# Transformer layers with attention, feed-forward, routed experts and token selection

A Trainium2 kernel in raw Bass, and a series of changes to it. Each change is traced through the code, then its result is given.

The kernel carries eight batches of 256 tokens through 24 attention items (cross, self and a second cross layer), a feed-forward stage, top-two routing to seven experts, and a final stage on selected tokens. Each engine's instruction stream is built by `side_by_side`, which merges generator programs in the order of the position numbers they yield, so a position fixes only the order within one engine. Between engines, order comes from the named semaphores: a DMA adds 16 on completion, a compute step adds 1. Residuals stay in `xres` and `hres`, the stacked operands `qst`, `kst` and `vext` rotate through `NSET` = 3 sets, and one PSUM tensor is cut into `S_PS`, `T_PS`, `PV_PS` and the three banks of `G`. Matrix operands are split into high and low parts to keep precision.

## The inputs

The reference program's inputs, by name, type and shape:

~~~text
x: float32 [8, 256, 256]
ctx_1024: float32 [8, 256, 256]
mask_Bx1x1xS2_ff0: float32 [8, 1, 1, 256]
L0_xattn_cq_w: float32 [256, 256]
L0_xattn_cq_b: float32 [256]
L0_xattn_ck_w: float32 [256, 256]
L0_xattn_ck_b: float32 [256]
L0_xattn_cv_w: float32 [256, 256]
L0_xattn_cv_b: float32 [256]
L0_xattn_co_w: float32 [256, 256]
L0_xattn_co_b: float32 [256]
L0_xattn_co_g: float32 [256]
L0_xattn_co_be: float32 [256]
L0_xattn_sq_w: float32 [256, 256]
L0_xattn_sq_b: float32 [256]
L0_xattn_sk_w: float32 [256, 256]
L0_xattn_sk_b: float32 [256]
L0_xattn_sv_w: float32 [256, 256]
L0_xattn_sv_b: float32 [256]
L0_xattn_so_w: float32 [256, 256]
L0_xattn_so_b: float32 [256]
L0_xattn_so_g: float32 [256]
L0_xattn_so_be: float32 [256]
L0_xattn_fi_w: float32 [256, 1024]
L0_xattn_fi_b: float32 [1024]
L0_xattn_fo_w: float32 [1024, 256]
L0_xattn_fo_b: float32 [256]
L0_xattn_fo_g: float32 [256]
L0_xattn_fo_be: float32 [256]
L0_ffn_router_w: float32 [8, 256]
L0_ffn_router_b: float32 [8]
L0_ffn_experts_inter: float32 [7, 256, 1024]
L0_ffn_experts_out: float32 [7, 1024, 256]
L1_xattn_W_q: float32 [256, 256]
L1_xattn_b_q: float32 [256]
L1_xattn_W_k: float32 [256, 256]
L1_xattn_b_k: float32 [256]
L1_xattn_W_v: float32 [256, 256]
L1_xattn_b_v: float32 [256]
L1_xattn_W_o: float32 [256, 256]
L1_xattn_b_o: float32 [256]
L1_ffn_w_router: float32 [256]
L1_ffn_W1: float32 [256, 1024]
L1_ffn_b1: float32 [1024]
L1_ffn_W2: float32 [1024, 256]
L1_ffn_b2: float32 [256]
~~~

## The kernel

This version passes the check below. Parts that the changes do not touch are left out, as marked.

~~~python
from contextlib import ExitStack
import concourse.bass as bass
import numpy as np
from concourse import mybir
F32 = mybir.dt.float32
F32R = mybir.dt.float32r
U32 = mybir.dt.uint32
ACT = mybir.ActivationFunctionType
ALU = mybir.AluOpType
AX = mybir.AxisListType
P = 128
B, S, D, H = 8, 256, 256, 16
DH = D // H
NT = B * S // P
TB = S // P
KD = D // P
HG = H // 2
F = 1024
KF = F // P
NE = 7
CAP = B * S // 8
K_SELECT = S // 2
EPS = 1e-5
QSCALE = float(1.0 / np.sqrt(DH))
MASK_ROW = 3 * DH
MAX_ROW = MASK_ROW + 2
SROWS = MASK_ROW + 2
NA = 2 * B
NSET = 3
STEP, F_STEP, E_STEP, M_STEP = 8, 6, 7, 5
T_F0 = STEP * (NA + 1) + 6.5
T_E0 = T_F0 + F_STEP * (B - 1) + 23.5
T_C0 = T_E0 + E_STEP * NE + 21
T_M0 = T_C0 + STEP * (B - 1) + 18.5
(R_CV, R_CO, R_CG, R_CBE, R_SV, R_SO, R_SG, R_SBE, R_FO, R_FG, R_FBE) = range(11)
(R_LV, R_LO, R_B2, R_RT) = range(4)
SEMS = '''x_ld0 x_ld1 w_ld0 w_ld1 w_ld2 w_ld3 wraw_ld0 wraw_ld1 w_lo_s rowsF_ld rowsC_ld small_ld rowsA_ld mw_ld mask_in mask_out mask_zero zero_out
    ctx_ld ctx_hi_s x_ld2 x_ld3 mask_ld0 mask_ld1 mask_ld2 stk_k0 stk_k1 stk_k2 stk_q0 stk_q1 stk_q2 stk_m0 stk_m1 stk_m2
    ident_s zeros_s init_d init_p vext_s cols_s mask_s w0_hi w0_lo rw_done consts_s
    xn_var xn_ready h_ready ctx_ready hT_ps hT_hi_s hT_ready q_ps q_hi_s q_split k_ps k_hi_s k_split v_ps v_ready
    s_ps s_max mT_ps m_row st_ps exp_done pv_ps o_ev oT_ps o_norm aT_ps aT_hi_s aT_ready op_ps res_s ln_var resb_ready
    fT_ps fT_hi_s fT_ready fc1_ps gelu hid_hi hid_ready fc2_ps fres_s f_var f_sc f_nrm f_norm x_add f_var2 f_sc2 fh_ready
    lT_ps lT_hi_s lT_ready log_ps lg_done rt_e rt_exp rt_m cum_ps rt_idx scat
    ew_ld0 ew_ld1 ew_ld2 ew_ld3 xe_ld0 xe_ld1 xT_ps xT_s efc1_ps erelu efc2_ps y_ready st_y0 st_y1 kst_one
    gat_ld0 gat_ld1 gat_ld2 gat_ld3 comb_a comb_s xh_s score_s spread_s srow_ps onehot sel_ps selT_s ohT_ps ohT_s sig_t
    mfc1_ps mgelu mfc2_ps proc_s upd_ps x_out st_out dchain pchain'''.split()
class Chain:
    def __init__(self, eng, sem):
        self.eng, self.sem, self.n = eng, sem, 0
    def __call__(self, ins):
        self.n += 1
        ins.then_inc(self.sem, 1)
        self.eng.wait_ge(self.sem, self.n)
def side_by_side(*programs):
    waiting = [(next(p), n, p) for n, p in enumerate(programs)]
    while waiting:
        step, n, p = min(waiting, key=lambda w: w[:2])
        waiting.remove((step, n, p))
        try:
            waiting.append((next(p), n, p))
        except StopIteration:
            pass
def build(nc, x, ctxT, mask, wA, colA, rowA, fi, fo, fib, rw, rb, ein, eout, wC, colC, rowC, w1, w2, b1, out):
    moe_in = nc.dram_tensor("moe_in", [NE * CAP, D], F32, kind="Internal").ap()
    moe_out = nc.dram_tensor("moe_out", [NE * CAP + 1, D], F32, kind="Internal").ap()
    mask_dram = nc.dram_tensor("mask_dram", [B + 1, 2, HG, S], F32, kind="Internal").ap()
# ... lines 67 to 69 left out
    def sb(name, shape, dt=F32):
        return scope[-1].enter_context(nc.sbuf_tensor(name, shape, dt))
    def sem(name):
        return scope[0].enter_context(nc.semaphore(name))
    with scope[0] as root:
        ps = root.enter_context(nc.psum_tensor("ps", [P, 8 * 512], F32))
        S_PS, T_PS, PV_PS = ps[:, 0:1024], ps[:, 1024:2048], ps[:, 2048:2560]
        G = [ps[:, 2560 + 512 * i:3072 + 512 * i] for i in range(3)]
# ... lines 78 to 129 left out
        KS = [P, HG, S]
# ... lines 131 to 148 left out
        W = [[(hi[:, i], lo[:, i]) for i in range(4)] for hi, lo in ((w0_hi, w0_lo), (w1_hi, w1_lo), (w0_hi, w0_lo))]
# ... lines 150 to 176 left out
        def xb(n):
            return xres[:, TB * (n % B):TB * (n % B) + TB, :]
        def used(n):
            return n // NSET + 1
        ITEMS = range(3 * B)
        CROSS, SELF, SECOND = 0, 1, 2
        def layer(n):
            return n // B
# ... lines 185 to 188 left out
        def start_of(n):
            return STEP * n if n < NA else T_C0 + STEP * (n - NA)
        def k_bank(n):
            return G[0] if n else G[2]
        def score_pair(n, p):
            return T_PS if n == first_of(n) and p % 2 else S_PS
        PARTS = {"q": (q_parts[:, 0], q_parts[:, 0], q_parts[:, 1]), "k": (k_parts[:, 0], k_parts[:, 1], k_parts[:, 0])}
        def srows(n):
            return MASK_ROW if layer(n) == SECOND else SROWS
        def max_row(n):
            return MASK_ROW if layer(n) == SECOND else MAX_ROW
        def kv_start(n):
            return T_E0 + (n - NA + 5) * E_STEP if n in (NA, NA + 1) else start_of(n)
        def gbuf(f):
# ... lines 203 to 207 left out
        LT = (c_hi[1], c_lo[1])
        def ffn_start(f):
            return T_F0 + F_STEP * f
        NCHUNK = 16
        T_CHUNK = [6 + 9 * i for i in range(8)] + [STEP * B + 30 + 9 * i for i in range(4)] + [T_E0 + 5 + 3 * i for i in range(4)]
# ... lines 213 to 222 left out
        GROUPS = [(0, 4), (4, 6), (6, 7), (7, 8)]
# ... lines 224 to 227 left out
        E_BUF = [0, 3, 1, 2, 0, 3, 0]
        E_USE = [E_BUF[:e].count(E_BUF[e]) for e in range(NE)]
# ... lines 230 to 234 left out
        XE = (attn, res)
        XT = [oext[:, 2 * i:2 * i + 2, :] for i in range(2)]
        YE = [flat(vext[0][:].rearrange("p t h e -> p t (h e)"))[:, 512 * i:512 * (i + 1)] for i in range(2)]
# ... lines 238 to 243 left out
        RT = dict(wts=0, rank=128, rmask=256, tmp=384, valid=512, slotx=640, gt=768, eq=1280, pick=1792, part=1920)
        with nc.Block() as block:
            @block.sync
            def _(sp):
                def setup():
                    yield -100
                    sp.dma_start(xres[:, 0:TB, :], x_t[:, 0:TB, :]).then_inc(sm["x_ld0"], 16)
                    yield -98
                    for i in (1, 0):
                        sp.dma_start(w0_raw[i], wA[i].rearrange("(k p) n -> p k n", p=P)).then_inc(sm[f"w_ld{i}"], 16)
                    sp.dma_start(cols[:, 0:4, :], colA).then_inc(sm["cols_s"], 16)
                    sp.dma_start(cols[:, 4:6, :], colC).then_inc(sm["cols_s"], 16)
                    sp.dma_start(xres[:, TB:2 * TB, :], x_t[:, TB:2 * TB, :]).then_inc(sm["x_ld1"], 16)
                    sp.dma_start(w0_raw[2], wA[2].rearrange("(k p) n -> p k n", p=P)).then_inc(sm["w_ld2"], 16)
                    sp.dma_start(rows[:, 0:2, :], rowA[0:2].unsqueeze(0).to_broadcast([P, 2, D])).then_inc(sm["rowsA_ld"], 16)
                    sp.dma_start(w0_raw[3], wA[3].rearrange("(k p) n -> p k n", p=P)).then_inc(sm["w_ld3"], 16)
                    sp.dma_start(xres[:, 2 * TB:4 * TB, :], x_t[:, 2 * TB:4 * TB, :]).then_inc(sm["x_ld2"], 16)
                    yield -6.4
                    sp.dma_start(xres[:, 4 * TB:NT, :], x_t[:, 4 * TB:NT, :]).then_inc(sm["x_ld3"], 16)
                    yield 10.5
                    sp.dma_start(rows[:, 2:8, :], rowA[2:8].unsqueeze(0).to_broadcast([P, 6, D])).then_inc(sm["small_ld"], 16)
                    sp.dma_start(fibc[:], fib).then_inc(sm["small_ld"], 16)
                    sp.dma_start(rbr[:], rb.to_broadcast([P, 8])).then_inc(sm["small_ld"], 16)
                    sp.dma_start(rw_raw[:], rw.rearrange("(k p) n -> p k n", p=P)).then_inc(sm["small_ld"], 16)
                    sp.dma_start(b1c[:], b1).then_inc(sm["small_ld"], 16)
                    sp.wait_ge(sm["zeros_s"], 1)
                    for i in range(NE * CAP // P):
                        yield 28 + 4 * i
                        sp.dma_start(moe_in[i * P:(i + 1) * P, :], zeros[:]).then_inc(sm["zero_out"], 16)
                    sp.dma_start(moe_out[NE * CAP:NE * CAP + 1, :], zeros[0:1, :]).then_inc(sm["zero_out"], 16)
                    yield STEP * B + 32
                    sp.wait_ge(sm["h_ready"], B)
                    sp.dma_start(rows[:, R_CO:R_CBE + 1, :], rowA[R_FO:R_FBE + 1].unsqueeze(0).to_broadcast([P, 3, D])).then_inc(sm["rowsF_ld"], 16)
                    yield T_F0 + 8
                    sp.wait_ge(sm["h_ready"], NA)
                    sp.dma_start(rows[:, R_SV:R_SBE + 1, :], rowC.unsqueeze(0).to_broadcast([P, 4, D])).then_inc(sm["rowsC_ld"], 16)
                    yield T_E0 + 2
                    sp.wait_ge(sm["fc1_ps"], KF // 2 * B)
                    sp.dma_start(m1w[:], w1.rearrange("(k p) n -> p k n", p=P)).then_inc(sm["mw_ld"], 16)
                    sp.dma_start(m2w[:], w2.rearrange("(k p) n -> p k n", p=P)).then_inc(sm["mw_ld"], 16)
                def weights():
                    for i in range(NCHUNK):
                        yield T_CHUNK[i] - (8 if i < 12 else 3)
                        if i >= 2:
                            sp.wait_ge(sm["w_lo_s"], i - 1)
                        src = chunk(i)[0]
                        dst = wraw[i % 2][:] if 4 <= i < 8 else wraw[i % 2][:].rearrange("p (a n) -> p a n", a=KD)
                        sp.dma_start(dst, src).then_inc(sm[f"wraw_ld{i % 2}"], 16)
                def context(n):
                    yield kv_start(n) - 20 if n else -99
                    done = n if n < B else n - B
                    if done:
                        sp.wait_ge(sm["ctx_ready"], done)
                    sp.dma_start(ctx_raw[:], ctxT[n % B].rearrange("(k p) s -> p k s", p=P)).then_inc(sm["ctx_ld"], 16)
                def stack(n, which):
                    j = n % NSET
                    dst = qst[j] if which == "q" else kst[j]
                    for s in range(2):
                        for c in range(3):
                            sp.dma_start(dst[64 * s + DH * c:64 * s + DH * (c + 1), :, :].bitcast(F32), PARTS[which][c][:, s, :].bitcast(F32)).then_inc(sm[f"stk_{which}{j}"], 16)
                def stack_k(n):
                    j = n % NSET
                    yield kv_start(n) - 5 if n else -9
                    if n >= NA + NSET or NSET <= n < NA:
                        sp.wait_ge(sm["st_ps"], HG * (n - NSET + 1))
                    elif n >= NA:
                        sp.wait_ge(sm["kst_one"], n - NA + 1)
                    elif n:
                        sp.wait_ge(sm["init_p"], 2 * n)
                    else:
                        sp.wait_ge(sm["init_d"], 2)
                    sp.wait_ge(sm["k_split"], n + 1)
                    stack(n, "k")
                    if n < B + NSET:
                        if n < B:
                            sp.wait_ge(sm["mask_out"], 32)
                        else:
                            sp.wait_ge(sm["mask_zero"], 16)
                        src = mask_dram[n] if n < B else mask_dram[B]
                        for s in range(2):
                            sp.dma_start(kst[j][64 * s + MASK_ROW:64 * s + MASK_ROW + 2, :, :].bitcast(F32), src).then_inc(sm[f"mask_ld{j}"], 16)
                def stack_q(n):
                    j, t0 = n % NSET, start_of(n)
                    yield t0 - 6.5
                    sp.wait_ge(sm["q_split"], n + 1)
                    if n >= NA + NSET or NSET <= n < NA:
                        sp.wait_ge(sm["st_ps"], HG * (n - NSET + 1))
                    elif n >= NA:
                        sp.wait_ge(sm["kst_one"], n - NA + 1)
                    elif n:
                        sp.wait_ge(sm["init_p"], 2 * n)
                    else:
                        sp.wait_ge(sm["init_d"], 2)
                    stack(n, "q")
                    yield t0 + 9.3
                    sp.wait_ge(sm["m_row"], n + 1)
                    for s in range(2):
                        r = 64 * s + max_row(n)
                        sp.dma_start(qst[j][r:r + 1, :, :].bitcast(F32), m_hi[HG * s:HG * (s + 1), :].bitcast(F32)).then_inc(sm[f"stk_m{j}"], 16)
# ... lines 343 to 355 left out
                def expert_tokens(e):
                    yield expert_start(e) - (4 if e < 2 else 8)
                    if e == 0:
                        sp.wait_ge(sm["scat"], 16 * 2 * NT)
                        sp.wait_ge(sm["x_add"], B)
                    if e >= 2:
# ... lines 362 to 375 left out
                sp.wait_ge(sm["st_out"], 16 * B)
                sp.wait_ge(sm["zero_out"], 16 * (NE * CAP // P + 1))
            @block.tensor
            def _(pe):
                def source(n):
                    return (hT_hi, hT_lo) if layer(n) == SELF else (c_hi[n % 2], c_lo[n % 2])
                def queries(n):
                    t0 = start_of(n)
                    yield t0 - 12
                    if n == 0:
                        pe.wait_ge(sm["ident_s"], 2)
                    if n == NA:
                        pe.wait_ge(sm["k_split"], n + 2)
                    elif n in (1, NA + 1):
                        pe.wait_ge(sm["q_split"], n)
                    elif n:
                        pe.wait_ge(sm["k_split"], n)
                    if layer(n) == SELF:
                        pe.wait_ge(sm["h_ready"], n - B + 1)
                    else:
                        pe.wait_ge(sm["xn_ready"], n + 1 if n < B else n - B + 1)
                    pe_transpose(pe, G[0], hb(n)).then_inc(sm["hT_ps"], 1)
                    yield t0 - 10
                    pe.wait_ge(sm["hT_ready"], n + 1)
                    if n == 0:
                        pe.wait_ge(sm["w0_lo"], 2)
                    elif n == B:
                        pe.wait_ge(sm["w_lo_s"], 4)
                    pe_project_T(pe, G[0], W[layer(n)][0], (hT_hi, hT_lo)).then_inc(sm["q_ps"], 1)
                def keys_values(n):
# ... lines 406 to 409 left out
                    elif n == NA + 1:
                        pe.wait_ge(sm["k_split"], n)
                    elif n and n != NA:
                        pe.wait_ge(sm["q_split"], n + 1)
# ... lines 414 to 417 left out
                    elif n == NA:
                        pe.wait_ge(sm["w_lo_s"], NCHUNK)
                    pe_project_T(pe, k_bank(n), W[layer(n)][1], source(n)).then_inc(sm["k_ps"], 1)
                    yield t0 - 4.7
# ... lines 422 to 431 left out
                def attention(n):
# ... lines 433 to 455 left out
                    if n >= last_item - 2:
                        if n == NA - 1:
                            pe.wait_ge(sm["fT_ready"], 1)
                        else:
                            pe.wait_ge(sm["k_split"], last_item)
                    for t in range(TB):
                        last = pe.transpose(G[0][0:H, t * P:(t + 1) * P], nmax[n % 2][:, t].rearrange("p s g -> p (s g)"), ident[:])
# ... lines 463 to 512 left out
                def ffn(f):
# ... lines 514 to 522 left out
                    for i, pair in enumerate((S_PS, T_PS)):
# ... lines 524 to 528 left out
                        elif i == 0:
                            pe.wait_ge(sm["w_lo_s"], 8)
                            pe.wait_ge(sm["s_max"], HG * NA)
                        else:
# ... lines 533 to 539 left out
                    for t in range(TB):
                        for k in range(KF):
                            yield t0 + 3.1 + 1.5 * t
                            if t == 0 and k % 4 == 0:
                                pe.wait_ge(sm["hid_ready"], 2 * f + k // 4 + 1)
                                if k == 0 and f == 0:
                                    pe.wait_ge(sm["w_lo_s"], 12)
                                    pe.wait_ge(sm["o_ev"], 4 * NA)
                                if k == 0 and f:
# ... lines 549 to 572 left out
                def route(g):
                    yield group_start(g) + 1.5
                    a, b = tiles_of(g)
                    masks = rt[:, RT["rmask"] + 8 * a:RT["rmask"] + 8 * b]
                    pe.wait_ge(sm["rt_m"], g + 1)
                    if g == 0:
                        pe.wait_ge(sm["consts_s"], 4)
                    n = 8 * (b - a)
                    pe.matmul(G[2][:, 0:n], tri, masks, start=True, stop=False)
                    for d in range(1, b - a):
                        pe.matmul(G[2][:, 8 * d:n], ones, masks[:, 0:n - 8 * d], start=False, stop=False)
                    pe.matmul(G[2][:, 0:n].rearrange("p (t e) -> p t e", e=8), ones, msum[:].unsqueeze(1).to_broadcast([P, b - a, 8]),
                              start=False, stop=True).then_inc(sm["cum_ps"], 1)
# ... lines 586 to 625 left out
                def mod(i):
# ... lines 627 to 653 left out
                    if i == 0:
                        pe.wait_ge(sm["mw_ld"], 32)
                        pe.wait_ge(sm["exp_done"], HG * 3 * B)
                    for m in range(KF):
# ... lines 658 to 677 left out
                    last.then_inc(sm["upd_ps"], 1)
                side_by_side(*(queries(n) for n in ITEMS), *(keys_values(n) for n in ITEMS), *(attention(n) for n in ITEMS),
                             *(ffn(f) for f in range(B)), *(route(g) for g in range(len(GROUPS))), *(expert(e) for e in range(NE)),
                             *(mod(i) for i in range(B)))
            @block.scalar
            def _(act):
                def setup():
                    yield -100
                    act.dma_start(mrow, mask).then_inc(sm["mask_in"], 16)
                    yield -96
                    act.wait_ge(sm["ctx_ld"], 16)
                    act.activation(c_hi[0][:], ctx_raw[:], ACT.Copy).then_inc(sm["ctx_hi_s"], 1)
                    for i, at in ((1, -95), (0, -94), (2, -11), (3, -3)):
                        yield at
                        act.wait_ge(sm[f"w_ld{i}"], 16)
                        act.activation(w0_hi[:, i], w0_raw[i], ACT.Copy, scale=QSCALE if i == 0 else 1.0).then_inc(sm["w0_hi"], 1)
                def mask_rows():
                    yield -93
                    act.wait_ge(sm["mask_s"], 1)
                    for c in range(2):
                        act.dma_start(mask_dram[0:B, c], mhl[:, c, :].bitcast(F32).unsqueeze(1).to_broadcast([B, HG, S])).then_inc(sm["mask_out"], 16)
                    yield -20
                    act.wait_ge(sm["zeros_s"], 1)
                    act.dma_start(mask_dram[B], zeros[0:2, :].unsqueeze(1).to_broadcast([2, HG, S])).then_inc(sm["mask_zero"], 16)
                def high(n, which, at):
                    part, col, bank = (q_parts, 2 * layer(n), G[0]) if which == "q" else (k_parts, 2 * layer(n) + 1, k_bank(n))
                    yield at
                    if n == 0 and which == "k":
                        act.wait_ge(sm["cols_s"], 35)
                    if n == NA and which == "k":
                        act.wait_ge(sm["rt_idx"], len(GROUPS))
                    act.wait_ge(sm[f"{which}_ps"], n + 1)
                    if n:
                        act.wait_ge(sm[f"stk_{which}{(n - 1) % NSET}"], 96 * used(n - 1))
                    for m in range(KD):
                        last = act.activation(part[:, 0, m, :], bank[:, m * S:(m + 1) * S], ACT.Identity, bias=cols[:, col, m:m + 1])
                    last.then_inc(sm[f"{which}_hi_s"], 1)
                def queries(n):
                    t0 = start_of(n)
                    yield t0 - 11.6
                    act.wait_ge(sm["hT_ps"], n + 1)
                    act.activation(flat(hT_hi[:]), G[0], ACT.Copy).then_inc(sm["hT_hi_s"], 1)
                    yield from high(n, "q", t0 - 9.4)
                def attention(n):
                    t0 = start_of(n)
                    for p in range(HG):
                        yield t0 + 11.6 + p
                        act.wait_ge(sm["st_ps"], HG * n + p + 1)
                        if n == NA and p < 4:
                            act.wait_ge(sm["efc2_ps"], NE)
                        if HG * n + p >= 4:
                            act.wait_ge(sm["pv_ps"], (HG * n + p - 4) // 2 + 1)
                        act.activation(probs[p % 4][:].rearrange("p i t s -> p (i t s)"), T_PS, ACT.Exp).then_inc(sm["exp_done"], 1)
                        if p in (3, 5, 7):
                            yield from evacuate(n, (p - 3) // 2)
                    yield from evacuate(n, 3)
                    yield t0 + 24
                    act.wait_ge(sm["aT_ps"], n + 1)
                    act.activation(flat(aT_hi[:]), G[1], ACT.Copy).then_inc(sm["aT_hi_s"], 1)
# ... lines 737 to 746 left out
                def ffn(f):
# ... lines 748 to 752 left out
                    for m in range(KF):
# ... lines 754 to 756 left out
                        if m == 0 and f == 0:
                            act.wait_ge(sm["small_ld"], 80)
                            act.wait_ge(sm["pv_ps"], 4 * NA)
                        if m == 0 and f >= 2:
# ... lines 761 to 776 left out
                def route(g):
                    yield group_start(g) + 0.5
                    a, b = tiles_of(g)
                    act.wait_ge(sm["rt_e"], g + 1)
                    act.activation(rt[:, RT["wts"] + 8 * a:RT["wts"] + 8 * b], rt[:, RT["tmp"] + 8 * a:RT["tmp"] + 8 * b], ACT.Exp).then_inc(sm["rt_exp"], 1)
                def expert(e):
                    t0, hidden = expert_start(e), e_hidden(e)
                    yield t0 - 1.2
                    act.wait_ge(sm["xT_ps"], e + 1)
                    if e >= 2:
                        act.wait_ge(sm["efc1_ps"], 2 * (e - 1))
                    act.activation(flat(XT[e % 2]), G[1], ACT.Copy).then_inc(sm["xT_s"], 1)
                    for i, pair in enumerate((S_PS, T_PS)):
                        yield t0 + 1.8 + 1.7 * i
                        act.wait_ge(sm["efc1_ps"], 2 * e + i + 1)
                        if e >= 2:
                            act.wait_ge(sm["efc2_ps"], e - 1)
                        elif e:
                            act.wait_ge(sm["hid_ready"], 2 * B)
                        act.activation(hidden[i], pair, ACT.Relu).then_inc(sm["erelu"], 1)
# ... lines 797 to 821 left out
            def _(gp):
                ch = Chain(gp, sm["pchain"])
                def setup():
                    yield -100
                    gp.memset(half[:], -0.5).then_inc(sm["ident_s"], 1)
                    ch(gp.memset(ident[:], 0.0))
                    gp.affine_select(out=ident[:], in_=ident[:], compare_op=ALU.not_equal, fill=1.0, base=0,
                                     pattern=[[-1, P]], channel_multiplier=1).then_inc(sm["ident_s"], 1)
                    gp.memset(zeros[:], 0.0).then_inc(sm["zeros_s"], 1)
                    gp.memset(qst[0][:].bitcast(F32), 1.0).then_inc(sm["init_d"], 1)
                    for j in range(NSET):
                        yield -14 + 8 * j
                        gp.memset(vext[j][:], 1.0).then_inc(sm["vext_s"], 1)
                        if j:
                            gp.memset(qst[j][:].bitcast(F32), 1.0).then_inc(sm["init_p"], 1)
                            gp.memset(kst[j][:].bitcast(F32), 1.0).then_inc(sm["init_p"], 1)
                    yield STEP * B + 36
                    gp.wait_ge(sm["zero_out"], 16 * (NE * CAP // P + 1))
                    gp.wait_ge(sm["mask_zero"], 16)
                    ch(gp.memset(tri, 1.0))
                    gp.affine_select(out=tri, in_=tri, compare_op=ALU.is_ge, fill=0.0, base=0, pattern=[[1, P]],
                                     channel_multiplier=-1).then_inc(sm["consts_s"], 1)
                    gp.memset(ones, 1.0).then_inc(sm["consts_s"], 1)
                    ch(gp.memset(lower[:], 1.0))
                    gp.affine_select(out=lower[:], in_=lower[:], compare_op=ALU.is_gt, fill=0.0, base=0, pattern=[[1, 8], [-1, 8]],
                                     channel_multiplier=0).then_inc(sm["consts_s"], 1)
                    gp.memset(msum[:], 0.0).then_inc(sm["consts_s"], 1)
                    gp.iota(rno[:], pattern=[[1, 2], [0, 8]], base=0, channel_multiplier=0, allow_small_or_imprecise_dtypes=True).then_inc(sm["consts_s"], 1)
                    gp.iota(ebase[:], pattern=[[CAP, 8]], base=-1 - NE * CAP, channel_multiplier=0,
                            allow_small_or_imprecise_dtypes=True).then_inc(sm["consts_s"], 1)
                    yield T_C0 + 20
                    gp.wait_ge(sm["w_lo_s"], NCHUNK)
                    ch(gp.memset(infront, 1.0))
                    gp.affine_select(out=infront, in_=infront, compare_op=ALU.is_gt, fill=0.0, base=0, pattern=[[P, TB], [-1, S]],
                                     channel_multiplier=1).then_inc(sm["consts_s"], 1)
                    gp.iota(slot_no, pattern=[[1, P]], base=0, channel_multiplier=0, allow_small_or_imprecise_dtypes=True).then_inc(sm["consts_s"], 1)
                def weights():
                    for i in range(NCHUNK):
# ... lines 860 to 869 left out
                        ch(gp.tensor_copy(hi, raw))
                        gp.tensor_tensor(lo, raw, hi.bitcast(F32), ALU.subtract).then_inc(sm["w_lo_s"], 1)
                def router_weights():
                    yield 20
                    gp.wait_ge(sm["small_ld"], 80)
                    ch(gp.tensor_copy(rw_hi[:], rw_raw[:]))
                    gp.tensor_tensor(rw_lo[:], rw_raw[:], rw_hi[:].bitcast(F32), ALU.subtract).then_inc(sm["rw_done"], 1)
                def context(n):
                    yield kv_start(n) - 15
                    i, count = n % 2, n if n < B else n - B
                    gp.wait_ge(sm["ctx_ld"], 16 * (count + 1))
                    if n == NA:
                        gp.wait_ge(sm["fc1_ps"], KF // 2 * B)
# ... lines 883 to 903 left out
                def attention(n):
                    a, t0 = layer(n), start_of(n)
                    if a != SELF:
                        yield t0 - 17
                        gp.wait_ge(sm["xn_var"], n + 1 if n < B else n - B + 1)
                        power(0)
                        last = normed(hb(n), xb(n), 0)
                        last.then_inc(sm["xn_ready"], 1)
                    yield t0 - 3
                    if a == SECOND:
                        gp.wait_ge(sm["xn_ready"], n - B + 1)
                        if n == NA:
                            gp.wait_ge(sm["rowsC_ld"], 16)
                        add_row(xb(n), R_SV + R_LO).then_inc(sm["resb_ready"], 1)
                    else:
                        if n == 0:
                            gp.wait_ge(sm["rowsA_ld"], 16)
                        elif n == B:
                            gp.wait_ge(sm["small_ld"], 80)
                        gp.wait_ge(sm["hT_ps"], n + 1)
                        add_row(hb(n), R_SO if a else R_CO).then_inc(sm["resb_ready"], 1)
                    yield t0 + 29
                    if n == 0:
                        gp.wait_ge(sm["small_ld"], 80)
                    gp.wait_ge(sm["ln_var"], n + 1)
                    power(1)
                    if a == SECOND:
                        normed(hb(n), xb(n), 1).then_inc(sm["h_ready"], 1)
                        gp.wait_ge(sm["h_ready"], n + 1)
                        gp.tensor_tensor(xb(n), xb(n), hb(n), ALU.add).then_inc(sm["xh_s"], 1)
                    else:
                        ch(normed(res, res, 1))
                        affine(hb(n), res[:], R_SG if a else R_CG, R_SBE if a else R_CBE).then_inc(sm["h_ready"], 1)
                def ffn(f):
                    t0 = ffn_start(f)
                    yield (STEP * (NA - 1) + 2.5) if f == 0 else t0 - 5
                    if f == 0:
                        gp.wait_ge(sm["rowsF_ld"], 16)
                    gp.wait_ge(sm["fT_ps"], f + 1)
                    add_row(hb(f), R_CO).then_inc(sm["resb_ready"], 1)
                    yield t0 + 7.5
                    gp.wait_ge(sm["f_var"], f + 1)
                    power(1)
                    spread_bias(1).then_inc(sm["f_sc"], 1)
                    yield t0 + 8.2
                    gp.wait_ge(sm["f_nrm"], f + 1)
                    affine(res[:], res[:], R_CG, R_CBE).then_inc(sm["f_norm"], 1)
                    yield t0 + 11
                    gp.wait_ge(sm["f_var2"], f + 1)
                    power(0)
                    spread_bias(0).then_inc(sm["f_sc2"], 1)
                def scatter(g):
                    a, b = tiles_of(g)
                    for t in range(a, b):
                        yield group_start(g) + 4 + 0.6 * (t - a)
                        if t == a:
                            gp.wait_ge(sm["rt_idx"], g + 1)
                            gp.wait_ge(sm["fh_ready"], GROUPS[g][1])
                            gp.wait_ge(sm["zero_out"], 16 * (NE * CAP // P + 1))
                        for r in range(2):
                            gp.indirect_dma_start(moe_in, bass.IndirectOffsetOnAxis(ap=slu[:, t, r:r + 1], axis=0), hres[:, t, :], None,
# ... lines 965 to 976 left out
                def mod(i):
                    yield mod_start(i) - 7
                    gp.wait_ge(sm["score_s"], i + 1)
                    if i:
                        gp.wait_ge(sm["srow_ps"], i)
                    else:
                        gp.wait_ge(sm["comb_s"], B)
                    gp.tensor_copy(spread[:], score[:, i].unsqueeze(2).to_broadcast([P, TB, P])).then_inc(sm["spread_s"], 1)
                side_by_side(setup(), weights(), router_weights(), *(context(n) for n in ITEMS if n and layer(n) != SELF), *(attention(n) for n in ITEMS),
                             *(ffn(f) for f in range(B)), *(scatter(g) for g in range(len(GROUPS))), *(gather(b) for b in range(B)),
                             *(mod(i) for i in range(B)))
            @block.vector
            def _(dve):
                ch = Chain(dve, sm["dchain"])
                def setup():
                    yield -100
                    dve.memset(kst[0][:].bitcast(F32), 1.0).then_inc(sm["init_d"], 1)
                    yield -96
                    dve.wait_ge(sm["ctx_hi_s"], 1)
                    dve.tensor_tensor(c_lo[0][:], ctx_raw[:], c_hi[0][:].bitcast(F32), ALU.subtract).then_inc(sm["ctx_ready"], 1)
                    yield -93
                    dve.wait_ge(sm["cols_s"], 32)
                    for i in (0, 2, 4):
                        dve.tensor_scalar(cols[:, i, :], cols[:, i, :], QSCALE, None, ALU.mult).then_inc(sm["cols_s"], 1)
                def mask_rows():
                    yield -94.5
                    dve.wait_ge(sm["mask_in"], 16)
                    ch(dve.tensor_scalar(mrow, mrow, -3.0e38, None, ALU.max))
                    ch(dve.tensor_copy(mhl[:, 0, :], mrow))
                    dve.tensor_tensor(mhl[:, 1, :], mrow, mhl[:, 0, :].bitcast(F32), ALU.subtract).then_inc(sm["mask_s"], 1)
                def first_weights():
                    for count, (i, at) in enumerate(((1, -95), (0, -94), (2, -10.9), (3, -3))):
                        yield at
                        dve.wait_ge(sm["w0_hi"], count + 1)
                        dve.scalar_tensor_tensor(w0_lo[:, i], w0_raw[i], QSCALE if i == 0 else 1.0, w0_hi[:, i].bitcast(F32),
                                                 ALU.mult, ALU.subtract).then_inc(sm["w0_lo"], 1)
                def second_stacks():
                    for e, j in ((2, 1), (3, 2), (6, 0)):
                        yield expert_start(e) + 8
                        dve.wait_ge(sm["efc2_ps"], e + 1)
                        dve.memset(kst[j][:].bitcast(F32), 1.0).then_inc(sm["kst_one"], 1)
                    yield T_C0 + 9
                    dve.wait_ge(sm["st_y0"], 16 * 4)
                    dve.wait_ge(sm["st_y1"], 16 * 3)
                    ch(dve.memset(vext[0][:], 1.0))
# ... lines 1022 to 1029 left out
                def low(dst_hi, dst_lo, bank):
                    return dve.tensor_tensor(flat(dst_lo[:]), bank, flat(dst_hi[:]).bitcast(F32), ALU.subtract)
                def split(n, which, at):
                    part, col, bank = (q_parts, 2 * layer(n), G[0]) if which == "q" else (k_parts, 2 * layer(n) + 1, k_bank(n))
                    yield at
                    if n == 0 and which == "k":
                        dve.wait_ge(sm["cols_s"], 35)
                    dve.wait_ge(sm[f"{which}_hi_s"], n + 1)
                    for m in range(KD):
                        last = dve.scalar_tensor_tensor(part[:, 1, m, :], bank[:, m * S:(m + 1) * S], cols[:, col, m:m + 1],
                                                        part[:, 0, m, :].bitcast(F32), ALU.add, ALU.subtract)
                    last.then_inc(sm[f"{which}_split"], 1)
                def queries(n):
                    t0 = start_of(n)
                    if layer(n) != SELF:
                        yield (-97, -25)[n] if n < 2 else t0 - 18
                        if n < 2:
                            dve.wait_ge(sm[f"x_ld{n}"], 16)
                        elif n == 2:
                            dve.wait_ge(sm["x_ld2"], 16)
                        elif n == 4:
                            dve.wait_ge(sm["x_ld3"], 16)
                        if n:
                            dve.wait_ge(sm["xn_ready"], n if n < B else n - B)
                        if layer(n) == SECOND:
                            dve.wait_ge(sm["comb_s"], n - NA + 1)
                        stats(xb(n), 0).then_inc(sm["xn_var"], 1)
                    yield t0 - 11.2
                    dve.wait_ge(sm["hT_hi_s"], n + 1)
                    low(hT_hi, hT_lo, G[0]).then_inc(sm["hT_ready"], 1)
                    yield from split(n, "q", t0 - 8.8)
                def values(n):
                    yield kv_start(n) - 4
                    j = n % NSET
                    dve.wait_ge(sm["v_ps"], n + 1)
                    if n == 0:
                        dve.wait_ge(sm["rowsA_ld"], 16)
                    if n == B:
                        dve.wait_ge(sm["small_ld"], 80)
                    if n == NA:
                        dve.wait_ge(sm["rowsC_ld"], 16)
                    if n >= NSET:
                        dve.wait_ge(sm["pv_ps"], 4 * (n - NSET + 1))
                    else:
                        dve.wait_ge(sm["vext_s"], n + 1)
                    for t in range(TB):
                        last = dve.tensor_tensor(vext[j][:, t, :, 0:DH], G[1][:, t * D:(t + 1) * D].rearrange("p (h d) -> p h d", d=DH),
                                                 rows[:, R_SV if layer(n) else R_CV, :].rearrange("p (h d) -> p h d", d=DH), ALU.add)
                    last.then_inc(sm["v_ready"], 1)
# ... lines 1079 to 1120 left out
                def ffn(f):
# ... lines 1122 to 1153 left out
                    dve.tensor_tensor(lg[:, TB * f:TB * (f + 1), :], G[2][:, 0:16].rearrange("p (t e) -> p t e", e=8),
                                      rbr[:].unsqueeze(1).to_broadcast([P, TB, 8]), ALU.add).then_inc(sm["lg_done"], 1)
                def route(g):
                    a, b = tiles_of(g)
# ... lines 1158 to 1168 left out
                    if g == 0:
                        dve.wait_ge(sm["stk_q0"], 96 * used(NA - 1))
                        dve.wait_ge(sm["stk_k0"], 96 * used(NA - 1))
                        dve.wait_ge(sm["consts_s"], 6)
                        ch(dve.memset(rt[:, RT["valid"]:RT["valid"] + 128], 0.0))
                    dve.wait_ge(sm["lg_done"], GROUPS[g][1])
                    ch(dve.tensor_reduce(red[:, a:b], lg[:, a:b, :], AX.X, ALU.max))
                    dve.tensor_tensor(tmp, lg[:, a:b, :], red[:, a:b].unsqueeze(2).to_broadcast(sh), ALU.subtract).then_inc(sm["rt_e"], 1)
                    yield group_start(g) + 1
                    dve.wait_ge(sm["rt_exp"], g + 1)
# ... lines 1179 to 1206 left out
                def expert(e):
                    yield expert_start(e) + 7.2
                    dve.wait_ge(sm["efc2_ps"], e + 1)
                    if e >= 2:
                        dve.wait_ge(sm[f"st_y{e % 2}"], 16 * (e // 2))
                    dve.tensor_copy(YE[e % 2], e_out(e)).then_inc(sm["y_ready"], 1)
                def keep(b):
                    yield T_E0 + 2 + 5 * b
                    if b == 0:
                        dve.wait_ge(sm["fh_ready"], B)
                    for t in range(TB * b, TB * b + TB):
                        last = dve.scalar_tensor_tensor(xres[:, t, :], hres[:, t, :], noop[:, t:t + 1], xres[:, t, :], ALU.mult, ALU.add)
                    ch(last)
                def combine(b):
                    yield start_of(NA + b) - 20.4
                    dve.wait_ge(sm[f"gat_ld{b % 4}"], 64 * (b // 4 + 1))
                    for r in range(2):
                        if r:
                            yield start_of(NA + b) - 19.4
                            dve.wait_ge(sm["comb_a"], b + 1)
                        for t in range(TB):
                            tile = TB * b + t
                            last = dve.scalar_tensor_tensor(xres[:, tile, :], gat[:, b % 4, t, r, :], wsel[:, tile, r:r + 1], xres[:, tile, :], ALU.mult, ALU.add)
                        last.then_inc(sm["comb_a" if r == 0 else "comb_s"], 1)
# ... lines 1231 to 1248 left out
                    yield t0 + 4.5
                    dve.wait_ge(sm["mfc2_ps"], i + 1)
                    dve.tensor_tensor(proc[:], PV_PS[:, 0:D], rows[:, R_SV + R_B2, :], ALU.add).then_inc(sm["proc_s"], 1)
                    yield t0 + 6
                    dve.wait_ge(sm["upd_ps"], i + 1)
                    dve.wait_ge(sm["xh_s"], i + 1)
                    for t in range(TB):
                        last = dve.scalar_tensor_tensor(xb(i)[:, t, :], PV_PS[:, t * D:(t + 1) * D], sig[:, i, t:t + 1], xb(i)[:, t, :], ALU.mult, ALU.add)
                    last.then_inc(sm["x_out"], 1)
                side_by_side(setup(), mask_rows(), first_weights(), second_stacks(), *(queries(n) for n in ITEMS), *(split(n, "k", kv_start(n) - 5.8 if n else -14.3) for n in ITEMS), *(values(n) for n in ITEMS),
                             *(attention(n) for n in ITEMS), *(ffn(f) for f in range(B)), *(route(g) for g in range(len(GROUPS))),
                             *(expert(e) for e in range(NE)), *(keep(b) for b in range(B)), *(combine(b) for b in range(B)), *(mod(i) for i in range(B)))
def kernel(**inputs):
    import numpy as _np
    import concourse.bacc as _bacc
    from concourse import mybir as _mybir
    from concourse.bass_utils import run_bass_kernel_spmd as _run
    g = {k: _np.asarray(v) for k, v in inputs.items()}
    def head_cols(w):
        return w.reshape(-1, 2, HG, DH).transpose(0, 1, 3, 2).reshape(w.shape)
# ... lines 1269 to 1291 left out
    for name, v in data.items():
        v = _np.ascontiguousarray(v)
        arrays[f"in_{name}"] = v
        args.append(nc.dram_tensor(f"in_{name}", v.shape, _mybir.dt.from_np(v.dtype), kind="ExternalInput").ap())
    args.append(nc.dram_tensor("out_0", (B * S, D), F32, kind="ExternalOutput").ap())
# ... lines 1297 to 1300 left out
~~~

## The check

Each version is built for the chip and then run in the instruction-level simulator with its race detector on. The run must end, and the outputs must be finite and agree with the reference within bounds. A version can fail by a data race (a PSUM bank conflict among them), a semaphore race, a deadlock, NaN or inf, wrong values, a read of memory that it has not written, or a refusal by the build. The simulator fills memory that was never written with NaN and refuses most reads of bytes that still belong to an earlier tile.

## Change 1, to the kernel above

~~~diff
--- before.py
+++ after.py
@@ -259,16 +259,16 @@
                     sp.dma_start(w0_raw[3], wA[3].rearrange("(k p) n -> p k n", p=P)).then_inc(sm["w_ld3"], 16)
                     sp.dma_start(xres[:, 2 * TB:4 * TB, :], x_t[:, 2 * TB:4 * TB, :]).then_inc(sm["x_ld2"], 16)
                     yield -6.4
-                    sp.dma_start(xres[:, 4 * TB:NT, :], x_t[:, 4 * TB:NT, :]).then_inc(sm["x_ld3"], 16)
+                    sp.dma_start(xres[:, 4 * TB:NT, :], x_t[:, 4 * TB:NT, :]).then_inc(sm["x_ld2"], 16)
                     yield 10.5
                     sp.dma_start(rows[:, 2:8, :], rowA[2:8].unsqueeze(0).to_broadcast([P, 6, D])).then_inc(sm["small_ld"], 16)
                     sp.dma_start(fibc[:], fib).then_inc(sm["small_ld"], 16)
                     sp.dma_start(rbr[:], rb.to_broadcast([P, 8])).then_inc(sm["small_ld"], 16)
                     sp.dma_start(rw_raw[:], rw.rearrange("(k p) n -> p k n", p=P)).then_inc(sm["small_ld"], 16)
                     sp.dma_start(b1c[:], b1).then_inc(sm["small_ld"], 16)
+                    yield 44
                     sp.wait_ge(sm["zeros_s"], 1)
                     for i in range(NE * CAP // P):
-                        yield 28 + 4 * i
                         sp.dma_start(moe_in[i * P:(i + 1) * P, :], zeros[:]).then_inc(sm["zero_out"], 16)
                     sp.dma_start(moe_out[NE * CAP:NE * CAP + 1, :], zeros[0:1, :]).then_inc(sm["zero_out"], 16)
                     yield STEP * B + 32
@@ -835,7 +835,7 @@
                         if j:
                             gp.memset(qst[j][:].bitcast(F32), 1.0).then_inc(sm["init_p"], 1)
                             gp.memset(kst[j][:].bitcast(F32), 1.0).then_inc(sm["init_p"], 1)
-                    yield STEP * B + 36
+                    yield STEP * B + 20
                     gp.wait_ge(sm["zero_out"], 16 * (NE * CAP // P + 1))
                     gp.wait_ge(sm["mask_zero"], 16)
                     ch(gp.memset(tri, 1.0))
~~~

The last `xres` load now increments `x_ld2` instead of `x_ld3`, the zero fills are issued together at 44, and GpSimd's constants move up to `STEP * B + 20`. Two things are to be checked: whether `x_ld2` at 16 proves that `xres[:, 2 * TB:4 * TB, :]` has landed, and whether every wait in the vector engine's `queries` names a semaphore that reaches its value.

SP loads `xres[:, 2 * TB:4 * TB, :]` in the group after `yield -98` and `xres[:, 4 * TB:NT, :]` after `yield -6.4`. Each adds 16 to `x_ld2`. The vector engine waits for 16 in `queries(2)`, at position 16 - 18 = -2. SP's nearest handshake ahead of -6.4 is `stack_q(0)` at -6.5, for `q_split` at 1, which the vector engine adds at -8.8, before its own wait at -2. Nothing therefore holds the second load back until the wait for 16 has passed.

The Trainium skill's page "DMA: Bandwidth & Descriptors" says that a DMA's 16 is counted by engines finishing independently and that completion is not FIFO per issuing engine. With both loads in flight, 16 can be made of increments from both, and `stats(xb(n), 0)` can read tiles that have not landed. This is a semaphore race on `x_ld2`.

`x_ld3` now has no increment, so the wait in `queries(4)`, at 32 - 18 = 14, could never pass. That second fault stands later in the same in-order vector queue, so the race is met first.

Verdict: it fails with a semaphore race.

Result: the version failed with a semaphore race.

~~~text
SemaphoreRace: SP (I-84) increments semaphore 120:x_ld2 from 16 to 32 and is not ordered after DVE (I-9869)'s wait for it >= 16, which can be met by SP (I-62) (incremented it to 16) and also by this update: on hardware the wait may pass after either.
~~~

## Change 2, to the kernel above

~~~diff
--- before.py
+++ after.py
@@ -35,7 +35,7 @@
 (R_CV, R_CO, R_CG, R_CBE, R_SV, R_SO, R_SG, R_SBE, R_FO, R_FG, R_FBE) = range(11)
 (R_LV, R_LO, R_B2, R_RT) = range(4)
 SEMS = '''x_ld0 x_ld1 w_ld0 w_ld1 w_ld2 w_ld3 wraw_ld0 wraw_ld1 w_lo_s rowsF_ld rowsC_ld small_ld rowsA_ld mw_ld mask_in mask_out mask_zero zero_out
-    ctx_ld ctx_hi_s x_ld2 x_ld3 mask_ld0 mask_ld1 mask_ld2 stk_k0 stk_k1 stk_k2 stk_q0 stk_q1 stk_q2 stk_m0 stk_m1 stk_m2
+    ctx_ld ctx_hi_s x_ld2 mask_ld0 mask_ld1 mask_ld2 stk_k0 stk_k1 stk_k2 stk_q0 stk_q1 stk_q2 stk_m0 stk_m1 stk_m2
     ident_s zeros_s init_d init_p vext_s cols_s mask_s w0_hi w0_lo rw_done consts_s
     xn_var xn_ready h_ready ctx_ready hT_ps hT_hi_s hT_ready q_ps q_hi_s q_split k_ps k_hi_s k_split v_ps v_ready
     s_ps s_max mT_ps m_row st_ps exp_done pv_ps o_ev oT_ps o_norm aT_ps aT_hi_s aT_ready op_ps res_s ln_var resb_ready
@@ -257,18 +257,18 @@
                     sp.dma_start(w0_raw[2], wA[2].rearrange("(k p) n -> p k n", p=P)).then_inc(sm["w_ld2"], 16)
                     sp.dma_start(rows[:, 0:2, :], rowA[0:2].unsqueeze(0).to_broadcast([P, 2, D])).then_inc(sm["rowsA_ld"], 16)
                     sp.dma_start(w0_raw[3], wA[3].rearrange("(k p) n -> p k n", p=P)).then_inc(sm["w_ld3"], 16)
+                    yield -6.4
                     sp.dma_start(xres[:, 2 * TB:4 * TB, :], x_t[:, 2 * TB:4 * TB, :]).then_inc(sm["x_ld2"], 16)
-                    yield -6.4
-                    sp.dma_start(xres[:, 4 * TB:NT, :], x_t[:, 4 * TB:NT, :]).then_inc(sm["x_ld3"], 16)
-                    yield 10.5
+                    yield 2
                     sp.dma_start(rows[:, 2:8, :], rowA[2:8].unsqueeze(0).to_broadcast([P, 6, D])).then_inc(sm["small_ld"], 16)
+                    sp.dma_start(xres[:, 4 * TB:NT, :], x_t[:, 4 * TB:NT, :]).then_inc(sm["x_ld2"], 16)
                     sp.dma_start(fibc[:], fib).then_inc(sm["small_ld"], 16)
                     sp.dma_start(rbr[:], rb.to_broadcast([P, 8])).then_inc(sm["small_ld"], 16)
                     sp.dma_start(rw_raw[:], rw.rearrange("(k p) n -> p k n", p=P)).then_inc(sm["small_ld"], 16)
                     sp.dma_start(b1c[:], b1).then_inc(sm["small_ld"], 16)
+                    yield 44
                     sp.wait_ge(sm["zeros_s"], 1)
                     for i in range(NE * CAP // P):
-                        yield 28 + 4 * i
                         sp.dma_start(moe_in[i * P:(i + 1) * P, :], zeros[:]).then_inc(sm["zero_out"], 16)
                     sp.dma_start(moe_out[NE * CAP:NE * CAP + 1, :], zeros[0:1, :]).then_inc(sm["zero_out"], 16)
                     yield STEP * B + 32
@@ -687,7 +687,7 @@
                     yield -96
                     act.wait_ge(sm["ctx_ld"], 16)
                     act.activation(c_hi[0][:], ctx_raw[:], ACT.Copy).then_inc(sm["ctx_hi_s"], 1)
-                    for i, at in ((1, -95), (0, -94), (2, -11), (3, -3)):
+                    for i, at in ((1, -95), (0, -94), (2, -60), (3, -30)):
                         yield at
                         act.wait_ge(sm[f"w_ld{i}"], 16)
                         act.activation(w0_hi[:, i], w0_raw[i], ACT.Copy, scale=QSCALE if i == 0 else 1.0).then_inc(sm["w0_hi"], 1)
@@ -835,7 +835,7 @@
                         if j:
                             gp.memset(qst[j][:].bitcast(F32), 1.0).then_inc(sm["init_p"], 1)
                             gp.memset(kst[j][:].bitcast(F32), 1.0).then_inc(sm["init_p"], 1)
-                    yield STEP * B + 36
+                    yield STEP * B + 20
                     gp.wait_ge(sm["zero_out"], 16 * (NE * CAP // P + 1))
                     gp.wait_ge(sm["mask_zero"], 16)
                     ch(gp.memset(tri, 1.0))
@@ -1005,7 +1005,7 @@
                     ch(dve.tensor_copy(mhl[:, 0, :], mrow))
                     dve.tensor_tensor(mhl[:, 1, :], mrow, mhl[:, 0, :].bitcast(F32), ALU.subtract).then_inc(sm["mask_s"], 1)
                 def first_weights():
-                    for count, (i, at) in enumerate(((1, -95), (0, -94), (2, -10.9), (3, -3))):
+                    for count, (i, at) in enumerate(((1, -95), (0, -94), (2, -60), (3, -30))):
                         yield at
                         dve.wait_ge(sm["w0_hi"], count + 1)
                         dve.scalar_tensor_tensor(w0_lo[:, i], w0_raw[i], QSCALE if i == 0 else 1.0, w0_hi[:, i].bitcast(F32),
@@ -1045,10 +1045,8 @@
                         yield (-97, -25)[n] if n < 2 else t0 - 18
                         if n < 2:
                             dve.wait_ge(sm[f"x_ld{n}"], 16)
-                        elif n == 2:
-                            dve.wait_ge(sm["x_ld2"], 16)
-                        elif n == 4:
-                            dve.wait_ge(sm["x_ld3"], 16)
+                        elif n in (2, 4):
+                            dve.wait_ge(sm["x_ld2"], 8 * n)
                         if n:
                             dve.wait_ge(sm["xn_ready"], n if n < B else n - B)
                         if layer(n) == SECOND:
~~~

The change puts both later `xres` loads on `x_ld2` with waits of 16 and 32, drops `x_ld3`, and moves several loads, weight splits, zero fills and constants. Two things are to be checked: whether the second load on `x_ld2` is issued only after the first has completed, and whether the `w0_hi` and `w0_lo` steps at their new positions wait only on work that can finish.

The load of `xres[:, 2 * TB:4 * TB, :]` stands after `yield -6.4`, that of `xres[:, 4 * TB:NT, :]` after `yield 2`. The vector engine waits for `x_ld2` at 16 in `queries(2)`, at 16 - 18 = -2, and later brings `q_split` to 2 in item 1's split, at 8 - 8.8 = -0.8. SP waits for `q_split` at 2 in `stack_q(1)`, at 8 - 6.5 = 1.5, ahead of `yield 2`. The second load is therefore issued only after the wait for 16 has passed. Up to then 16 can come from the first load alone, and 32 in `queries(4)`, at 14, needs both.

The scalar engine's steps at -60 and -30 wait for `w_ld2` and `w_ld3`, loaded in SP's -98 group with no wait ahead. Its wait for `mask_s` at -93 is fed by the vector step at -94.5, which stands behind `x_ld0`, `ctx_hi_s`, `w0_hi` at 1 and `mask_in`, all produced earlier. The vector steps at -60 and -30 then wait for `w0_hi` at 3 and 4, added in the same order 1, 0, 2, 3. No step waits on later work.

Verdict: it passes the check.

Result: the version passed the check.

## Change 3, on top of change 2

~~~diff
--- before.py
+++ after.py
@@ -34,7 +34,7 @@
 T_M0 = T_C0 + STEP * (B - 1) + 18.5
 (R_CV, R_CO, R_CG, R_CBE, R_SV, R_SO, R_SG, R_SBE, R_FO, R_FG, R_FBE) = range(11)
 (R_LV, R_LO, R_B2, R_RT) = range(4)
-SEMS = '''x_ld0 x_ld1 w_ld0 w_ld1 w_ld2 w_ld3 wraw_ld0 wraw_ld1 w_lo_s rowsF_ld rowsC_ld small_ld rowsA_ld mw_ld mask_in mask_out mask_zero zero_out
+SEMS = '''x_ld0 x_ld1 w_ld0 w_ld1 w_ld2 w_ld3 wraw_ld0 wraw_ld1 w_lo_s rowsF_ld rowsC_ld small_ld rowsA_ld mw_ld mask_in mask_out zero_out
     ctx_ld ctx_hi_s x_ld2 mask_ld0 mask_ld1 mask_ld2 stk_k0 stk_k1 stk_k2 stk_q0 stk_q1 stk_q2 stk_m0 stk_m1 stk_m2
     ident_s zeros_s init_d init_p vext_s cols_s mask_s w0_hi w0_lo rw_done consts_s
     xn_var xn_ready h_ready ctx_ready hT_ps hT_hi_s hT_ready q_ps q_hi_s q_split k_ps k_hi_s k_split v_ps v_ready
@@ -252,12 +252,12 @@
                     for i in (1, 0):
                         sp.dma_start(w0_raw[i], wA[i].rearrange("(k p) n -> p k n", p=P)).then_inc(sm[f"w_ld{i}"], 16)
                     sp.dma_start(cols[:, 0:4, :], colA).then_inc(sm["cols_s"], 16)
-                    sp.dma_start(cols[:, 4:6, :], colC).then_inc(sm["cols_s"], 16)
                     sp.dma_start(xres[:, TB:2 * TB, :], x_t[:, TB:2 * TB, :]).then_inc(sm["x_ld1"], 16)
                     sp.dma_start(w0_raw[2], wA[2].rearrange("(k p) n -> p k n", p=P)).then_inc(sm["w_ld2"], 16)
                     sp.dma_start(rows[:, 0:2, :], rowA[0:2].unsqueeze(0).to_broadcast([P, 2, D])).then_inc(sm["rowsA_ld"], 16)
                     sp.dma_start(w0_raw[3], wA[3].rearrange("(k p) n -> p k n", p=P)).then_inc(sm["w_ld3"], 16)
-                    yield -6.4
+                    sp.dma_start(cols[:, 4:6, :], colC).then_inc(sm["cols_s"], 16)
+                    yield -12
                     sp.dma_start(xres[:, 2 * TB:4 * TB, :], x_t[:, 2 * TB:4 * TB, :]).then_inc(sm["x_ld2"], 16)
                     yield 2
                     sp.dma_start(rows[:, 2:8, :], rowA[2:8].unsqueeze(0).to_broadcast([P, 6, D])).then_inc(sm["small_ld"], 16)
@@ -312,16 +312,13 @@
                         sp.wait_ge(sm["init_p"], 2 * n)
                     else:
                         sp.wait_ge(sm["init_d"], 2)
-                    sp.wait_ge(sm["k_split"], n + 1)
-                    stack(n, "k")
                     if n < B + NSET:
-                        if n < B:
-                            sp.wait_ge(sm["mask_out"], 32)
-                        else:
-                            sp.wait_ge(sm["mask_zero"], 16)
+                        sp.wait_ge(sm["mask_out"], 48)
                         src = mask_dram[n] if n < B else mask_dram[B]
                         for s in range(2):
                             sp.dma_start(kst[j][64 * s + MASK_ROW:64 * s + MASK_ROW + 2, :, :].bitcast(F32), src).then_inc(sm[f"mask_ld{j}"], 16)
+                    sp.wait_ge(sm["k_split"], n + 1)
+                    stack(n, "k")
                 def stack_q(n):
                     j, t0 = n % NSET, start_of(n)
                     yield t0 - 6.5
@@ -692,13 +689,12 @@
                         act.wait_ge(sm[f"w_ld{i}"], 16)
                         act.activation(w0_hi[:, i], w0_raw[i], ACT.Copy, scale=QSCALE if i == 0 else 1.0).then_inc(sm["w0_hi"], 1)
                 def mask_rows():
-                    yield -93
+                    yield -59
                     act.wait_ge(sm["mask_s"], 1)
                     for c in range(2):
                         act.dma_start(mask_dram[0:B, c], mhl[:, c, :].bitcast(F32).unsqueeze(1).to_broadcast([B, HG, S])).then_inc(sm["mask_out"], 16)
-                    yield -20
                     act.wait_ge(sm["zeros_s"], 1)
-                    act.dma_start(mask_dram[B], zeros[0:2, :].unsqueeze(1).to_broadcast([2, HG, S])).then_inc(sm["mask_zero"], 16)
+                    act.dma_start(mask_dram[B], zeros[0:2, :].unsqueeze(1).to_broadcast([2, HG, S])).then_inc(sm["mask_out"], 16)
                 def high(n, which, at):
                     part, col, bank = (q_parts, 2 * layer(n), G[0]) if which == "q" else (k_parts, 2 * layer(n) + 1, k_bank(n))
                     yield at
@@ -837,7 +833,7 @@
                             gp.memset(kst[j][:].bitcast(F32), 1.0).then_inc(sm["init_p"], 1)
                     yield STEP * B + 20
                     gp.wait_ge(sm["zero_out"], 16 * (NE * CAP // P + 1))
-                    gp.wait_ge(sm["mask_zero"], 16)
+                    gp.wait_ge(sm["mask_out"], 48)
                     ch(gp.memset(tri, 1.0))
                     gp.affine_select(out=tri, in_=tri, compare_op=ALU.is_ge, fill=0.0, base=0, pattern=[[1, P]],
                                      channel_multiplier=-1).then_inc(sm["consts_s"], 1)
@@ -998,8 +994,7 @@
                     dve.wait_ge(sm["cols_s"], 32)
                     for i in (0, 2, 4):
                         dve.tensor_scalar(cols[:, i, :], cols[:, i, :], QSCALE, None, ALU.mult).then_inc(sm["cols_s"], 1)
-                def mask_rows():
-                    yield -94.5
+                    yield -92
                     dve.wait_ge(sm["mask_in"], 16)
                     ch(dve.tensor_scalar(mrow, mrow, -3.0e38, None, ALU.max))
                     ch(dve.tensor_copy(mhl[:, 0, :], mrow))
@@ -1253,7 +1248,7 @@
                     for t in range(TB):
                         last = dve.scalar_tensor_tensor(xb(i)[:, t, :], PV_PS[:, t * D:(t + 1) * D], sig[:, i, t:t + 1], xb(i)[:, t, :], ALU.mult, ALU.add)
                     last.then_inc(sm["x_out"], 1)
-                side_by_side(setup(), mask_rows(), first_weights(), second_stacks(), *(queries(n) for n in ITEMS), *(split(n, "k", kv_start(n) - 5.8 if n else -14.3) for n in ITEMS), *(values(n) for n in ITEMS),
+                side_by_side(setup(), first_weights(), second_stacks(), *(queries(n) for n in ITEMS), *(split(n, "k", kv_start(n) - 5.8 if n else -14.3) for n in ITEMS), *(values(n) for n in ITEMS),
                              *(attention(n) for n in ITEMS), *(ffn(f) for f in range(B)), *(route(g) for g in range(len(GROUPS))),
                              *(expert(e) for e in range(NE)), *(keep(b) for b in range(B)), *(combine(b) for b in range(B)), *(mod(i) for i in range(B)))
 def kernel(**inputs):
~~~

The change folds `mask_zero` into `mask_out` with every wait at 48, issues the mask-row copies before the `k_split` wait, and reorders the mask and `cols` set-up. Two things are to be checked: whether all three `mask_dram` writes can reach `mask_out` at 48 without a circular wait, and whether the mask-row copies into `kst[j]` start only once that buffer is free.

The scalar engine issues all three `mask_dram` writes at -59, behind `mask_s` at 1 and `zeros_s` at 1. The vector engine makes `mask_s` at -92, behind `mask_in` (a scalar DMA at -100), `cols_s` at 32 (two SP loads in the -98 group, no wait ahead), and `x_ld0`, `ctx_hi_s` and `w0_hi` up to 2, which come from SP at -100 and the scalar engine at -96 to -94. The scalar step at -60 needs only `w_ld2`, and GpSimd makes `zeros_s` in its group at -100. No link needs scalar work after -59. Three writes give 48, every wait asks for 48, and only all three complete can meet it.

In `stack_k` the copies follow the buffer wait: `init_d` at 2 for item 0, which covers the `kst[0]` memset; `init_p` at 2 and 4 for items 1 and 2; `st_ps` at 8 * (n - 2) for items 3 to 10, all eight pairs of item n - 3. That line also releases `kst[j]` for `stack(n, "k")`. The copies read `mask_dram` and write rows 48 and 49 of each half, while `stack` writes rows 0 to 47, so the `k_split` wait concerns only the stack.

Verdict: it passes the check.

Result: the version passed the check.

## Change 4, on top of change 2

~~~diff
--- before.py
+++ after.py
@@ -257,7 +257,6 @@
                     sp.dma_start(w0_raw[2], wA[2].rearrange("(k p) n -> p k n", p=P)).then_inc(sm["w_ld2"], 16)
                     sp.dma_start(rows[:, 0:2, :], rowA[0:2].unsqueeze(0).to_broadcast([P, 2, D])).then_inc(sm["rowsA_ld"], 16)
                     sp.dma_start(w0_raw[3], wA[3].rearrange("(k p) n -> p k n", p=P)).then_inc(sm["w_ld3"], 16)
-                    yield -6.4
                     sp.dma_start(xres[:, 2 * TB:4 * TB, :], x_t[:, 2 * TB:4 * TB, :]).then_inc(sm["x_ld2"], 16)
                     yield 2
                     sp.dma_start(rows[:, 2:8, :], rowA[2:8].unsqueeze(0).to_broadcast([P, 6, D])).then_inc(sm["small_ld"], 16)
@@ -698,7 +697,7 @@
                         act.dma_start(mask_dram[0:B, c], mhl[:, c, :].bitcast(F32).unsqueeze(1).to_broadcast([B, HG, S])).then_inc(sm["mask_out"], 16)
                     yield -20
                     act.wait_ge(sm["zeros_s"], 1)
-                    act.dma_start(mask_dram[B], zeros[0:2, :].unsqueeze(1).to_broadcast([2, HG, S])).then_inc(sm["mask_zero"], 16)
+                    act.dma_start(mask_dram[B], zeros[0:2, :].unsqueeze(1).to_broadcast([2, HG, S])).then_inc(sm["mask_out"], 16)
                 def high(n, which, at):
                     part, col, bank = (q_parts, 2 * layer(n), G[0]) if which == "q" else (k_parts, 2 * layer(n) + 1, k_bank(n))
                     yield at
~~~

The first `x_ld2` load joins the opening group of loads, and the `mask_dram[B]` write now increments `mask_out` instead of `mask_zero`. Two things are to be checked: whether `mask_out` at 32 proves that both `mask_dram[0:B, c]` writes have landed, and whether the waits on `mask_zero` in `stack_k` and in GpSimd's `setup` can still be met.

The scalar engine issues the two `mask_dram[0:B, c]` writes at -93 and the `mask_dram[B]` write at -20. All three now add 16 to `mask_out`, 48 in total. Ahead of the third stands only `act.wait_ge(sm["zeros_s"], 1)`; the scalar steps between, at -60 and -30, wait for `w_ld2` and `w_ld3`. Nothing holds the third back until the first two have completed. SP waits for `mask_out` at 32 in `stack_k(0)`, at -9, and then copies from `mask_dram[0]`.

According to the Trainium skill's page "DMA: Bandwidth & Descriptors", DMAs issued on one queue do not complete in FIFO order, and a partial count on a semaphore shared by DMAs in flight does not tell which bytes landed. The second and third writes can make 32 while the first is unfinished. The wait has two ways to be met, a semaphore race, and the copy can read mask rows not yet written.

`mask_zero` has lost its only increment, so `stack_k(8)`, at 59, and GpSimd's `setup`, at 84, would wait for 16 for ever. The first stands behind position -9 in SP's own queue, and GpSimd's stands behind its wait for item 0's `ln_var`, so the race at -9 is met first.

Verdict: it fails with a semaphore race.

Result: the version failed with a semaphore race.

~~~text
SemaphoreRace: SP (I-74) waits for semaphore $115 mask_out >= 32, which can be met by Activation (I-7363) (incremented it to 16), Activation (I-7364) (incremented it to 32) and also by Activation (I-7364) (incremented it to 32), Activation (I-7370) (incremented it to 48): on hardware the wait may pass after either.
~~~
